# A change to a kernel

A Trainium2 kernel in raw Bass. Each change is traced through the code before it is run; then its result is given, and at the end why.

## The inputs

The reference program's inputs, by name, type and shape:

~~~text
L0_attn_x: float32 [4, 512, 256]
L0_attn_Wq: float32 [256, 256]
L0_attn_bq: float32 [256]
L0_attn_Wk: float32 [256, 256]
L0_attn_bk: float32 [256]
L0_attn_Wv: float32 [256, 256]
L0_attn_bv: float32 [256]
L0_attn_Wo: float32 [256, 256]
L0_attn_bo: float32 [256]
L0_ffn_ln_gamma: float32 [256]
L0_ffn_ln_beta: float32 [256]
L0_ffn_spline_bases: float32 [64, 4, 16]
L0_ffn_spline_slopes: float32 [64, 4, 16]
L0_ffn_output_scale: float32 [64]
~~~

## The kernel

This version passes the check below. Parts that the changes do not touch are left out, as marked.

~~~python
from contextlib import ExitStack
import concourse.bass as bass
from concourse import mybir
F32 = mybir.dt.float32
F32R = mybir.dt.float32r
BF16 = mybir.dt.bfloat16
ALU = mybir.AluOpType
ACT = mybir.ActivationFunctionType
AX = mybir.AxisListType
P = 128
NB, SEQ, F = 4, 512, 256
T = SEQ // P
NT = NB * T
KC = F // P
H, DH = 4, 64
UB = H * T
NU = NB * UB
NTILE, DS, GRID = 64, 4, 16
NCL = 8
EPS = 1e-5
FAR = 1e38
MAGIC = 1.5 * 2.0 ** 23
TW = 2 * DS * GRID + 1 + 2 * DS
TG, TS, TGA, TBE = 0, DS * GRID, 2 * DS * GRID, 2 * DS * GRID + 1
TBT = TBE + DS
CW = P + KC * NTILE + NTILE + GRID
GROUPS = [(n, 2) for n in range(0, NT - 2, 2)] + [(NT - 2, 1), (NT - 1, 1)]
GT = 2
CHUNKS = [(0, NT // 2), (NT // 2, NT // 2)]
TURN, WEIGH = 3, 4
NS = 3
PREP_PE = [("xt0", -12), ("xt1", -11), ("q0", -10), ("k0", -8), ("q1", -7), ("k1", -5), ("va", -4), ("vb", -3)]
FIRST_PREP_PE = [("xt0", -12), ("xt1", -11), ("q0", -10), ("k0", -9), ("q1", -8), ("k1", 0), ("va", 1), ("vb", 2)]
X_STATS, X_NORM = (-16, -15), (-14, -13)
POST_PE = [("ft", 1), ("o", 3), ("yt", 10), ("key", 12), ("oht", 14), ("ga", 15)]
NORM, O_COPY, ATTN_STATS, RESIDUAL, X1_STATS, YN, CHOOSE, PICKED, EXTREMES = 1, 4, 5, 7, 8, 10, 13, 15, 17
POST_ACT = {"ft": 2, "yt": 11, "oht": 15, "ga": 16}
def base_slot(j):
    n, size = GROUPS[j]
    return (n + size) * H - 1 + WEIGH
def prep_slots(b):
    return [(name, UB * b + at) for name, at in (FIRST_PREP_PE if b == 0 else PREP_PE)]
def all_fills():
    fills = [(at, name, b) for b in range(NB) for name, at in prep_slots(b)]
    fills += [(base_slot(j) + at, name, j) for j in range(len(GROUPS)) for name, at in POST_PE]
    return sorted(fills, key=lambda f: f[0])
FILLS = all_fills()
ORDER = {(name, i): at for at, (_, name, i) in enumerate(FILLS)}
LAST_SLOT = base_slot(len(GROUPS) - 1) + EXTREMES
def bank_of(name, i):
    return ORDER[name, i] % 2
def filled_count(name, i):
    return ORDER[name, i] // 2 + 1
def on_dve(g):
    return g % 4 == 3
def sandwich(nc, x, wq, bq, wk, bk, wv, bv, wo, bo, gamma, beta, bases, slopes, oscale, consts, out):
    with ExitStack() as ctx:
        def sb(name, shape, dt=F32):
            return ctx.enter_context(nc.sbuf_tensor(name, shape, dt))
        def sem(name):
            return ctx.enter_context(nc.semaphore(name))
        x_in = sb("x_in", [P, NT, F])
        x1 = sb("x1", [P, NT, F])
        xn = sb("xn", [P, T, F])
        xnT_hi, xnT_lo = sb("xnT_hi", [P, KC, SEQ], F32R), sb("xnT_lo", [P, KC, SEQ], F32R)
        W = {n: sb("w" + n, [P, KC, F]) for n in "qkvo"}
# ... lines 67 to 77 left out
        V = sb("V", [P, 2, T, H, DH + 1])
# ... lines 79 to 83 left out
        featsT = sb("featsT", [P, GT, KC, P])
        attn = sb("attn", [P, GT, F])
        yn = sb("yn", [P, GT, F])
        signT = sb("signT", [P, KC, GT * P], BF16)
        route = sb("route", [P, KC, NTILE], BF16)
        slp = sb("slp", [P, KC, GRID])
        ssum = sb("ssum", [P, KC])
        ssgn = sb("ssgn", [P, KC])
        keys = sb("keys", [P, GT, NTILE])
        kmax = sb("kmax", [P, GT])
        onehot = sb("onehot", [P, NT, NTILE], BF16)
        onehotT = sb("onehotT", [NTILE, NT, P], BF16)
        table = sb("table", [NTILE, TW])
        table_rest = sb("table_rest", [NTILE, TW])
        table_b = [sb(f"table_b{i}", [NTILE, TW], BF16) for i in range(3)]
        G = sb("G", [P, NT, TW])
        pick = sb("pick", [P, GT, F])
        far = sb("far", [P, 2, GT, NTILE])
        nsl = sb("nsl", [P, NT, DS])
        xsl = sb("xsl", [P, NT, DS])
        tmn = sb("tmn", [P, 2, GT])
        acc = sb("acc", [P, 2, NTILE])
        st6 = sb("st6", [P, T, 6])
        st6a = sb("st6a", [P, GT, 6])
        st61 = sb("st61", [P, GT, 6])
        mvx = sb("mvx", [P, T, 2])
        rx = sb("rx", [P, T])
        mva = sb("mva", [P, NT, 2])
        ra = sb("ra", [P, NT])
# ... lines 113 to 144 left out
        psS = [ctx.enter_context(nc.psum_tensor(f"psS{i}", [P, SEQ], F32)) for i in range(NS)]
        psT = ctx.enter_context(nc.psum_tensor("psT", [P, SEQ], F32))
        psV = [ctx.enter_context(nc.psum_tensor(f"psV{i}", [P, SEQ], F32)) for i in range(2)]
        psX = [ctx.enter_context(nc.psum_tensor(f"psX{i}", [P, SEQ], F32)) for i in range(2)]
# ... lines 149 to 161 left out
        x_stats, x_rstd, xn_ready = sem("x_stats"), sem("x_rstd"), sem("xn_ready")
# ... lines 163 to 169 left out
        o_copied, a_stats, a_rstd, x1_stats, x1_scale = (sem("o_copied"), sem("a_stats"), sem("a_rstd"),
                                                         sem("x1_stats"), sem("x1_scale"))
        yn_ready, sign_ready, key_copied, onehot_ready = (sem("yn_ready"), sem("sign_ready"),
                                                          sem("key_copied"), sem("onehot_ready"))
        onehotT_ready, picked, gathered = sem("onehotT_ready"), sem("picked"), sem("gathered")
        nsl_ready = sem("nsl_ready")
        acc_ready, accT_ready, tmm_ready, lohi_filled = (sem("acc_ready"), sem("accT_ready"),
                                                         sem("tmm_ready"), sem("lohi_filled"))
# ... lines 178 to 180 left out
                                                     sem("res_ready"))
        dve_chain, pool_chain = sem("dve_chain"), sem("pool_chain")
        def copied_out(name, i):
            return {"xt0": (xnT_ready, 2 * i + 1), "xt1": (xnT_ready, 2 * i + 2),
                    "q0": (qk_ready, 4 * i + 1), "k0": (qk_ready, 4 * i + 2),
                    "q1": (qk_ready, 4 * i + 3), "k1": (qk_ready, 4 * i + 4),
                    "va": (v_ready, 2 * i + 1), "vb": (v_ready, 2 * i + 2),
                    "ft": (featsT_ready, i + 1), "o": (o_copied, i + 1), "yt": (sign_ready, i + 1),
                    "key": (key_copied, i + 1), "oht": (onehotT_ready, i + 1), "ga": (gathered, i + 1)}[name]
        def run(attention, tasks, turned_weights=lambda s: None):
            tasks = sorted(tasks, key=lambda task: task[0])
            for s in range(min(0, tasks[0][0]), max(LAST_SLOT, NU + WEIGH) + 1):
                if s >= 0:
                    attention(s)
                for at, step, args in tasks:
                    if at == s:
                        step(*args)
                if s >= 0:
                    turned_weights(s)
        def prep(name, emit, later=1):
            return [(at + later, emit, (b,)) for b in range(NB) for n, at in prep_slots(b) if n == name]
        def post(at, emit):
            return [(base_slot(j) + at, emit, (j,)) for j in range(len(GROUPS))]
        class Chain:
            def __init__(self, eng, s):
                self.eng, self.s, self.n = eng, s, 0
            def __call__(self, ins):
                self.n += 1
                ins.then_inc(self.s, 1)
                self.eng.wait_ge(self.s, self.n)
        def spread(eng, n):
            return eng.tensor_tensor(put[:, n, :].rearrange("p (n j) -> p n j", j=DS),
                                     onehot[:, n, :].unsqueeze(2).broadcast_to([P, NTILE, DS]),
                                     delta[:, n:n + 1, :].broadcast_to([P, NTILE, DS]), ALU.mult)
        def by_pool(n):
            return n % 3 == 2
        block = ctx.enter_context(nc.Block())
        @block.sync
        def _(sp):
            def load_x(b):
                sp.dma_start(x_in[:, T * b:T * b + T], x[b].rearrange("(p t) f -> p t f", t=T)).then_inc(x_loaded, 16)
            load_x(0)
            for n, w in (("q", wq), ("k", wk), ("v", wv)):
# ... lines 224 to 237 left out
            for b in range(1, NB):
                sp.wait_ge(x_loaded, 16 * b)
                load_x(b)
            for b in range(NB):
                for i in range(2):
                    sp.wait_ge(res_ready, 2 * b + i + 1)
                    sp.dma_start(out[b].rearrange("(p t) f -> p t f", t=T)[:, 2 * i:2 * i + 2],
                                 res[:, T * b + 2 * i:T * b + 2 * i + 2]).then_inc(stored, 16)
            sp.wait_ge(stored, 16 * 2 * NB)
        @block.gpsimd
        def _(pool):
            chain = Chain(pool, pool_chain)
            def x_scale(b):
                pool.wait_ge(x_stats, b + 1)
                chain(pool.tensor_scalar(vt[0][:, 0:T], mvx[:, :, 1], EPS, None, ALU.add))
                pool.tensor_tensor(rx[:], vt[0][:, 0:T], mhalf[:, 0:T], ALU.pow).then_inc(x_rstd, 1)
            def attn_scale(j):
                n, size = GROUPS[j]
                r = slice(n, n + size)
                pool.wait_ge(a_stats, j + 1)
                chain(pool.tensor_scalar(vt[1][:, r], mva[:, r, 1], EPS, None, ALU.add))
                pool.tensor_tensor(ra[:, r], vt[1][:, r], mhalf[:, r], ALU.pow).then_inc(a_rstd, 1)
            def yn_scale(j):
                n, size = GROUPS[j]
                r = slice(n, n + size)
                pool.wait_ge(x1_stats, j + 1)
                chain(pool.tensor_scalar(vt[2][:, r], mv1[:, r, 1], 1.0 + EPS, EPS * EPS, ALU.mult, ALU.add))
                chain(pool.tensor_tensor(r12[:, r], vt[2][:, r], mhalf[:, r], ALU.pow))
                chain(pool.tensor_scalar(nm1[:, r], mv1[:, r, 0], -1.0, None, ALU.mult))
                pool.tensor_tensor(nb12[:, r], nm1[:, r], r12[:, r], ALU.mult).then_inc(x1_scale, 1)
            def later_scales(j):
                n, size = GROUPS[j]
                r = slice(n, n + size)
                chain(pool.tensor_scalar(vt[3][:, r], mv1[:, r, 1], EPS, None, ALU.add))
                chain(pool.tensor_tensor(r1[:, r], vt[3][:, r], mhalf[:, r], ALU.pow))
                chain(pool.tensor_tensor(vt[4][:, r], r1[:, r], r1[:, r], ALU.mult))
                chain(pool.tensor_tensor(vy[:, r], vt[4][:, r], mv1[:, r, 1], ALU.mult))
                chain(pool.tensor_scalar(vt[3][:, r], vy[:, r], EPS, None, ALU.add))
                pool.tensor_tensor(sy[:, r], vt[3][:, r], phalf[:, r], ALU.pow).then_inc(scales_ready, 1)
            def pick_features(j):
                n, size = GROUPS[j]
                pool.wait_ge(onehot_ready, j + 1)
                for i in range(size):
                    ins = pool.tensor_tensor(pick[:, i, :].rearrange("p (n j) -> p n j", j=DS),
                                             yn[:, i, :].rearrange("p (n j) -> p n j", j=DS),
                                             onehot[:, n + i, :].unsqueeze(2).broadcast_to([P, NTILE, DS]),
                                             ALU.mult)
                ins.then_inc(picked, 1)
            pool.memset(V[:, :, :, :, DH:DH + 1], 1.0).then_inc(ones_set, 1)
            pool.memset(phalf[:], 0.5)
            chain(pool.memset(mhalf[:], -0.5))
            def split_table(_):
                pool.wait_ge(table_loaded, 16 * 5)
                chain(pool.tensor_copy(table_b[0][:], table[:]))
                chain(pool.tensor_tensor(table_rest[:], table[:], table_b[0][:], ALU.subtract))
                chain(pool.tensor_copy(table_b[1][:], table_rest[:]))
                pool.tensor_tensor(table_b[2][:], table_rest[:], table_b[1][:],
                                   ALU.subtract).then_inc(table_ready, 1)
            run(lambda s: None,
                [(UB * b + X_STATS[1], x_scale, (b,)) for b in range(NB)] + [(0, split_table, (0,))]
                + post(ATTN_STATS, attn_scale) + post(X1_STATS, yn_scale) + post(X1_STATS, later_scales)
                + post(CHOOSE, pick_features))
            for k, (n0, size) in enumerate(CHUNKS):
                r = slice(n0, n0 + size)
                pool.wait_ge(var3_ready, k + 1)
                pool.tensor_tensor(r3[:, r], s2[:, r], mhalf[:, r], ALU.pow).then_inc(r3_ready, 1)
            for k, (n0, size) in enumerate(CHUNKS):
                pool.wait_ge(c_ready, k + 1)
                for n in range(n0, n0 + size):
                    if by_pool(n):
                        spread(pool, n).then_inc(put_ready, 1)
        @block.scalar
        def _(act):
            def await_fill(name, i):
                act.wait_ge(filled[bank_of(name, i)], filled_count(name, i))
                return psX[bank_of(name, i)]
            def xn_turned(c):
                def step(b):
                    ps = await_fill(f"xt{c}", b)
                    act.copy(xnT_hi[:, c, :], ps[:]).then_inc(xnT_hi_ready, 1)
                return step
            def projected(name, m):
                def step(b):
                    ps = await_fill(f"{name}{m}", b)
                    i, hi = (0, q_hi) if name == "q" else (1, k_hi)
                    act.activation(hi[:, b % 2, m, :], ps[:], ACT.Identity, bias=bias_qk[:, i, m:m + 1],
                                   scale=1.0).then_inc(qk_hi_ready, 1)
                return step
            def feats_turned(j):
                size = GROUPS[j][1]
                ps = await_fill("ft", j)
                act.copy(featsT[:, 0:size].rearrange("p t c q -> p (t c q)"),
                         ps[:, 0:size * F]).then_inc(featsT_ready, 1)
            def normalize_y(j):
                n, size = GROUPS[j]
                act.wait_ge(x1_scale, j + 1)
                if j >= 1:
                    act.wait_ge(picked, j)
                for i in range(size):
                    ins = act.activation(yn[:, i, :], x1[:, n + i, :], ACT.Identity,
                                         bias=nb12[:, n + i:n + i + 1], scale=r12[:, n + i:n + i + 1])
                ins.then_inc(yn_ready, 1)
            def signs(j):
                size = GROUPS[j][1]
                ps = await_fill("yt", j)
                for c in range(KC):
                    ins = act.activation(signT[:, c, 0:size * P], ps[:, c * GT * P:c * GT * P + size * P],
                                         ACT.Sign, bias=gbT[:, 1, c:c + 1], scale=gbT[:, 0, c:c + 1])
                ins.then_inc(sign_ready, 1)
            def onehot_turned(j):
                n, size = GROUPS[j]
                ps = await_fill("oht", j)
                act.copy(onehotT[:, n:n + size, :].rearrange("q n p -> q (n p)"),
                         ps[0:NTILE, :].bitcast(BF16)[:, 0:size * P]).then_inc(onehotT_ready, 1)
            def rows_gathered(j):
                n, size = GROUPS[j]
                ps = await_fill("ga", j)
                act.copy(G[:, n:n + size, :].rearrange("p n w -> p (n w)"),
                         ps[:, 0:size * TW]).then_inc(gathered, 1)
            def exp(g):
                act.wait_ge(max_ready, g + 1)
                if g >= 4:
                    act.wait_ge(turned, g - 3)
                act.activation(probs[:, g % 4, :], psS[g % NS][:], ACT.Exp, bias=nmax[:, g % 8:g % 8 + 1],
                               scale=1.0).then_inc(probs_ready, 1)
            def copy_turned(g):
                act.wait_ge(turned, g + 1)
                if g >= 4:
                    act.wait_ge(pv_done, g - 3)
                act.copy(probsT[:, g % 4, :], psT[:]).then_inc(turned_act, 1)
            def attention(s):
                if s < NU:
                    exp(s)
            def turned_weights(s):
                if 0 <= s - TURN < NU and not on_dve(s - TURN):
                    copy_turned(s - TURN)
# ... lines 374 to 379 left out
            act.mul(bias_qk[:, 1, :], bqk[:, 1, :], 1.0).then_inc(bias_ready, 1)
            for n, f in (("q", 0.5), ("k", 1.0), ("v", 1.0)):
                act.wait_ge(w_loaded[n], 16)
                act.mul(W_hi[n][:], W[n][:], f).then_inc(w_hi_ready[n], 1)
            act.wait_ge(bias_ready, 1)
            def slope_signs(_):
                act.wait_ge(ssum_ready, 1)
                act.activation(ssgn[:], ssum[:], ACT.Sign).then_inc(ssgn_ready, 1)
                act.wait_ge(gbT_loaded, 32)
            tasks = post(POST_ACT["ft"], feats_turned) + post(YN, normalize_y) + post(POST_ACT["yt"], signs)
            tasks += post(POST_ACT["oht"], onehot_turned) + post(POST_ACT["ga"], rows_gathered)
            tasks += prep("xt0", xn_turned(0)) + prep("xt1", xn_turned(1))
            for m in range(KC):
                tasks += prep(f"q{m}", projected("q", m)) + prep(f"k{m}", projected("k", m))
            tasks += [(1, slope_signs, (0,))]
            run(attention, tasks, turned_weights)
            for k, (n0, size) in enumerate(CHUNKS):
                act.wait_ge(c_ready, k + 1)
                for n in range(n0, n0 + size):
                    act.activation(rows_b[:, n, :], x1[:, n, :], ACT.Identity, bias=c0[:, n:n + 1],
                                   scale=c1[:, n:n + 1]).then_inc(rows_ready, 1)
        @block.vector
        def _(dve):
            chain = Chain(dve, dve_chain)
            def await_fill(name, i):
                dve.wait_ge(filled[bank_of(name, i)], filled_count(name, i))
                return psX[bank_of(name, i)]
            def aggregate(mean_var, six, count, done):
                for t in range(count):
                    ins = dve.bn_aggr(mean_var(t), six[:, t, :])
                ins.then_inc(done, 1)
            def x_statistics(b, i):
                if i == 0:
                    dve.wait_ge(x_loaded, 16 * (b + 1))
                for t in (2 * i, 2 * i + 1):
                    ins = dve.bn_stats(st6[:, t, :], x_in[:, T * b + t, :])
                if i == 1:
                    chain(ins)
                    aggregate(lambda t: mvx[:, t, :], st6, T, x_stats)
            def x_norm(b, i):
                dve.wait_ge(x_rstd, b + 1)
                for t in (2 * i, 2 * i + 1):
                    ins = dve.tensor_scalar(xn[:, t, :], x_in[:, T * b + t, :], mvx[:, t, 0:1],
                                            rx[:, t:t + 1], ALU.subtract, ALU.mult)
                ins.then_inc(xn_ready, 1)
            def xn_low(c):
                def step(b):
                    ps = await_fill(f"xt{c}", b)
                    dve.wait_ge(xnT_hi_ready, 2 * b + c + 1)
                    dve.tensor_tensor(xnT_lo[:, c, :], ps[:], xnT_hi[:, c, :], ALU.subtract).then_inc(xnT_ready, 1)
                return step
            def projected_low(name, m):
                def step(b):
                    ps = await_fill(f"{name}{m}", b)
                    i, hi, lo = (0, q_hi, q_lo) if name == "q" else (1, k_hi, k_lo)
                    dve.wait_ge(qk_hi_ready, 4 * b + 2 * m + i + 1)
                    dve.scalar_tensor_tensor(out=lo[:, b % 2, m, :], in0=ps[:], scalar=bias_qk[:, i, m:m + 1],
                                             in1=hi[:, b % 2, m, :], op0=ALU.add,
                                             op1=ALU.subtract).then_inc(qk_ready, 1)
                return step
            def values(name, t0):
                def step(b):
                    ps = await_fill(name, b)
                    for t in (t0, t0 + 1):
                        ins = dve.tensor_tensor(
                            V[:, b % 2, t, :, 0:DH],
                            ps[:, (t - t0) * F:(t - t0 + 1) * F].rearrange("p (h d) -> p h d", h=H),
                            bv_rows[:].rearrange("p (h d) -> p h d", h=H), ALU.add)
                    ins.then_inc(v_ready, 1)
                return step
            def row_max(g):
                dve.wait_ge(scores_ready, g + 1)
                dve.tensor_reduce(nmax[:, g % 8:g % 8 + 1], psS[g % NS][:], AX.X, ALU.max,
                                  negate=True).then_inc(max_ready, 1)
            def copy_turned(g):
                dve.wait_ge(turned, g + 1)
                if g >= 4:
                    dve.wait_ge(pv_done, g - 3)
                dve.tensor_copy(probsT[:, g % 4, :], psT[:]).then_inc(turned_dve, 1)
            def head_norm(n):
                dve.wait_ge(pv_done, H * n + H)
                o = psV[n % 2][:, 0:H * (DH + 1)].rearrange("p (h d) -> p h d", h=H)
                chain(dve.reciprocal(rsum[:, n % 2, :], o[:, :, DH]))
                at = next(n - n0 for n0, size in GROUPS if n0 <= n < n0 + size)
                dve.tensor_tensor(feats[:, at, :].rearrange("p (h d) -> p h d", h=H), o[:, :, 0:DH],
                                  rsum[:, n % 2, :].unsqueeze(2).broadcast_to([P, H, DH]),
                                  ALU.mult).then_inc(feats_ready, 1)
            def attn_copy(j):
                size = GROUPS[j][1]
                ps = await_fill("o", j)
                if j >= 1:
                    dve.wait_ge(x1_ready, j)
                dve.tensor_tensor(attn[:, 0:size, :], ps[:, 0:size * F].rearrange("p (t f) -> p t f", t=size),
                                  bo_rows[:].unsqueeze(1).broadcast_to([P, size, F]),
                                  ALU.add).then_inc(o_copied, 1)
            def attn_statistics(j):
                n, size = GROUPS[j]
                dve.wait_ge(o_copied, j + 1)
                for t in range(size):
                    ins = dve.bn_stats(st6a[:, t, :], attn[:, t, :])
                chain(ins)
                aggregate(lambda t: mva[:, n + t, :], st6a, size, a_stats)
            def residual(j):
                n, size = GROUPS[j]
                dve.wait_ge(a_rstd, j + 1)
                for i in range(size):
                    ins = dve.scalar_tensor_tensor(out=x1[:, n + i, :], in0=attn[:, i, :],
                                                   scalar=ra[:, n + i:n + i + 1], in1=x_in[:, n + i, :],
                                                   op0=ALU.mult, op1=ALU.add)
                ins.then_inc(x1_ready, 1)
            def x1_statistics(j):
                n, size = GROUPS[j]
                dve.wait_ge(x1_ready, j + 1)
                for t in range(size):
                    ins = dve.bn_stats(st61[:, t, :], x1[:, n + t, :])
                chain(ins)
                aggregate(lambda t: mv1[:, n + t, :], st61, size, x1_stats)
            def choose(j):
                n, size = GROUPS[j]
                ps = await_fill("key", j)
                ks = keys[:, 0:size, :]
                dve.tensor_tensor(ks, ps[:, 0:size * NTILE].rearrange("p (t n) -> p t n", t=size),
                                  tie.unsqueeze(1).broadcast_to([P, size, NTILE]), ALU.add).then_inc(key_copied, 1)
                dve.wait_ge(key_copied, j + 1)
                chain(dve.tensor_reduce(kmax[:, 0:size], ks, AX.X, ALU.max))
                dve.tensor_tensor(onehot[:, n:n + size, :], ks,
                                  kmax[:, 0:size].unsqueeze(2).broadcast_to([P, size, NTILE]),
                                  ALU.is_equal).then_inc(onehot_ready, 1)
                dve.wait_ge(onehot_ready, j + 1)
                dve.tensor_scalar(far[:, j % 2, 0:size, :], onehot[:, n:n + size, :], -2 * FAR, FAR, ALU.mult, ALU.add)
            def picked_features(j):
                n, size = GROUPS[j]
                dve.wait_ge(picked, j + 1)
                dve.tensor_reduce(nsl[:, n:n + size, :], pick[:, 0:size, :].rearrange("p t (n j) -> p t j n", j=DS),
                                  AX.X, ALU.add).then_inc(nsl_ready, 1)
            def extremes(j):
                n, size = GROUPS[j]
                r = slice(n, n + size)
                dve.wait_ge(nsl_ready, j + 1)
                dve.wait_ge(gathered, j + 1)
                chain(dve.tensor_tensor(xsl[:, r, :], nsl[:, r, :], G[:, r, TBE:TBE + DS], ALU.mult))
                chain(dve.tensor_tensor(xsl[:, r, :], xsl[:, r, :], G[:, r, TBT:TBT + DS], ALU.add))
                dve.tensor_reduce(tmn[:, 0, 0:size], xsl[:, r, :], AX.X, ALU.min)
                chain(dve.tensor_reduce(tmn[:, 1, 0:size], xsl[:, r, :], AX.X, ALU.max, negate=True))
                for t in range(size):
                    for e in range(2):
                        ins = dve.scalar_tensor_tensor(out=acc[:, e, :], in0=far[:, j % 2, t, :],
                                                       scalar=tmn[:, e, t:t + 1], in1=acc[:, e, :],
                                                       op0=ALU.max, op1=ALU.min)
                    if n + t < NT - 1:
                        chain(ins)
                    else:
                        ins.then_inc(acc_ready, 1)
            def attention(s):
                if s < NU:
                    row_max(s)
            def turned_weights(s):
                if 0 <= s - TURN < NU and on_dve(s - TURN):
                    copy_turned(s - TURN)
            def low_parts(_):
                for n, f in (("q", 0.5), ("k", 1.0), ("v", 1.0)):
                    dve.wait_ge(w_loaded[n], 16)
                    dve.wait_ge(w_hi_ready[n], 1)
                    dve.scalar_tensor_tensor(out=W_lo[n][:].rearrange("p c f -> p (c f)"),
                                             in0=W[n][:].rearrange("p c f -> p (c f)"), scalar=f,
                                             in1=W_hi[n][:].rearrange("p c f -> p (c f)"),
                                             op0=ALU.mult, op1=ALU.subtract).then_inc(w_lo_ready[n], 1)
                dve.wait_ge(bias_ready, 1)
                dve.wait_ge(bv_loaded, 16)
            def route_signs(_):
                dve.wait_ge(slp_loaded, 16)
                dve.tensor_reduce(ssum[:], slp[:], AX.X, ALU.add).then_inc(ssum_ready, 1)
                dve.wait_ge(consts_loaded, 16)
                dve.tensor_copy(ident_b[:], ident).then_inc(ident_b_ready, 1)
                dve.wait_ge(bo_loaded, 16)
            def route_matrix(_):
                dve.wait_ge(ssgn_ready, 1)
                for c in range(KC):
                    ins = dve.tensor_scalar(route[:, c, :], rmask[:, c, :], ssgn[:, c:c + 1], None, ALU.mult)
                ins.then_inc(route_ready, 1)
            dve.memset(acc[:], FAR)
            tasks = [(H * n + H - 1 + WEIGH + NORM, head_norm, (n,)) for n in range(NT)]
            tasks += post(O_COPY, attn_copy) + post(ATTN_STATS, attn_statistics)
            tasks += post(RESIDUAL, residual) + post(X1_STATS, x1_statistics)
            tasks += post(CHOOSE, choose) + post(PICKED, picked_features) + post(EXTREMES, extremes)
            tasks += [(X_STATS[1], low_parts, (0,)), (0, route_signs, (0,)), (1, route_matrix, (0,))]
            tasks += [(UB * b + X_STATS[i], x_statistics, (b, i)) for b in range(NB) for i in range(2)]
            tasks += [(UB * b + X_NORM[i], x_norm, (b, i)) for b in range(NB) for i in range(2)]
            tasks += prep("xt0", xn_low(0)) + prep("xt1", xn_low(1))
            for m in range(KC):
                tasks += prep(f"q{m}", projected_low("q", m)) + prep(f"k{m}", projected_low("k", m))
            tasks += prep("va", values("va", 0)) + prep("vb", values("vb", 2))
            run(attention, tasks, turned_weights)
            dve.wait_ge(accT_ready, 1)
            chain(dve.tensor_reduce(tmm[:], psT[0:NTILE, 0:2 * P].rearrange("p (e n) -> p e n", e=2),
                                    AX.X, ALU.min))
            chain(dve.tensor_copy(tmm_b[0][:], tmm[:]))
            chain(dve.tensor_tensor(tmm_rest[:], tmm[:], tmm_b[0][:], ALU.subtract))
            chain(dve.tensor_copy(tmm_b[1][:], tmm_rest[:]))
            dve.tensor_tensor(tmm_b[2][:], tmm_rest[:], tmm_b[1][:], ALU.subtract).then_inc(tmm_ready, 1)
            dve.wait_ge(lohi_filled, 1)
            chain(dve.tensor_copy(lohi[:], psS[0][:, 0:2 * NT].rearrange("p (n e) -> p n e", e=2)))
            chain(dve.scalar_tensor_tensor(out=rden[:], in0=lohi[:, :, 1], scalar=-1.0,
                                           in1=lohi[:, :, 0], op0=ALU.mult, op1=ALU.subtract))
            chain(dve.tensor_scalar(rden[:], rden[:], 1e-8, None, ALU.add))
            dve.reciprocal(rden[:], rden[:])
            chain(dve.tensor_tensor(u16[:], xsl[:], lohi[:, :, 0].unsqueeze(2).broadcast_to([P, NT, DS]),
# ... lines 587 to 594 left out
            def evaluate(k, n0, size):
# ... lines 596 to 622 left out
                dve.scalar_tensor_tensor(out=s2[:, r], in0=s2[:, r], scalar=EPS, in1=c0[:, r],
                                         op0=ALU.add, op1=ALU.subtract).then_inc(var3_ready, 1)
            def constants(k, n0, size):
                r = slice(n0, n0 + size)
                dve.wait_ge(r3_ready, k + 1)
                dve.tensor_tensor(delta[:, r, :], delta[:, r, :],
                                  r3[:, r].unsqueeze(2).broadcast_to([P, size, DS]), ALU.mult)
                chain(dve.tensor_tensor(c1[:, r], r1[:, r], r3[:, r], ALU.mult))
                dve.tensor_tensor(s1[:, r], s1[:, r], r3[:, r], ALU.mult)
                dve.tensor_tensor(s2[:, r], mva[:, r, 0], ra[:, r], ALU.mult)
                chain(dve.tensor_tensor(c0[:, r], nm1[:, r], c1[:, r], ALU.mult))
                chain(dve.tensor_tensor(c0[:, r], c0[:, r], s1[:, r], ALU.subtract))
                chain(dve.tensor_tensor(c0[:, r], c0[:, r], s2[:, r], ALU.subtract))
                dve.tensor_scalar(c1[:, r], c1[:, r], 1.0, None, ALU.add).then_inc(c_ready, 1)
            def finish(n0, size):
                for n in range(n0, n0 + size):
                    if not by_pool(n):
                        spread(dve, n).then_inc(put_dve, 1)
                for n in range(n0, n0 + size):
# ... lines 642 to 647 left out
                    if n % 2:
                        ins.then_inc(res_ready, 1)
            dve.wait_ge(scales_ready, len(GROUPS))
            for k, (n0, size) in enumerate(CHUNKS):
                evaluate(k, n0, size)
# ... lines 653 to 656 left out
        def _(pe):
            def fill(name, emit, source):
                def step(i):
                    at = ORDER[name, i]
                    if at >= 2:
                        pe.wait_ge(*copied_out(FILLS[at - 2][1], FILLS[at - 2][2]))
                    pe.wait_ge(*source(i))
                    emit(psX[at % 2], i).then_inc(filled[at % 2], 1)
                return step
            def turn_xn(c):
                def emit(ps, b):
                    for t in range(T):
                        ins = pe.transpose(ps[:, t * P:(t + 1) * P], xn[:, t, c * P:(c + 1) * P], ident)
                    return ins
                return emit
            def parts(out, a_hi, a_lo, b_hi, b_lo, first, last):
                pe.matmul(out, a_hi, b_lo, start=first, stop=False)
                pe.matmul(out, a_lo, b_hi, start=False, stop=False)
                return pe.matmul(out, a_hi, b_hi, start=False, stop=last)
            def project(name, m):
                cols = slice(m * P, (m + 1) * P)
                def emit(ps, b):
                    if b == 0 and m == 0:
                        pe.wait_ge(w_lo_ready[name], 1)
                    for c in range(KC):
                        ins = parts(ps[:], W_hi[name][:, c, cols], W_lo[name][:, c, cols],
                                    xnT_hi[:, c, :], xnT_lo[:, c, :], c == 0, c == KC - 1)
                    return ins
                return emit
            def project_v(t0):
                def emit(ps, b):
                    if b == 0 and t0 == 0:
                        pe.wait_ge(w_lo_ready["v"], 1)
                    for t in (t0, t0 + 1):
                        rows = slice(t * P, (t + 1) * P)
                        for c in range(KC):
                            ins = parts(ps[:, (t - t0) * F:(t - t0 + 1) * F], xnT_hi[:, c, rows],
                                        xnT_lo[:, c, rows], W_hi["v"][:, c, :], W_lo["v"][:, c, :],
                                        c == 0, c == KC - 1)
                    return ins
                return emit
            def turn_feats(ps, j):
                for i in range(GROUPS[j][1]):
                    for c in range(KC):
                        ins = pe.transpose(ps[:, i * F + c * P:i * F + (c + 1) * P],
                                           feats[:, i, c * P:(c + 1) * P], ident)
                return ins
            def project_o(ps, j):
                if j == 0:
                    pe.wait_ge(w_loaded["o"], 16)
                for i in range(GROUPS[j][1]):
                    for c in range(KC):
                        ins = pe.matmul(ps[:, i * F:(i + 1) * F], featsT[:, i, c, :], W["o"][:, c, :],
                                        start=(c == 0), stop=(c == KC - 1))
                return ins
            def turn_yn(ps, j):
                for c in range(KC):
                    for i in range(GROUPS[j][1]):
                        ins = pe.transpose(ps[:, (c * GT + i) * P:(c * GT + i + 1) * P],
                                           yn[:, i, c * P:(c + 1) * P], ident)
                return ins
            def key_sums(ps, j):
                if j == 0:
                    pe.wait_ge(route_ready, 1)
                for i in range(GROUPS[j][1]):
                    for c in range(KC):
                        ins = pe.matmul(ps[:, i * NTILE:(i + 1) * NTILE], signT[:, c, i * P:(i + 1) * P],
                                        route[:, c, :], start=(c == 0), stop=(c == KC - 1))
                return ins
            def turn_onehot(ps, j):
                n, size = GROUPS[j]
                if j == 0:
                    pe.wait_ge(ident_b_ready, 1)
                for i in range(size):
                    ins = pe.transpose(ps[0:NTILE, :].bitcast(BF16)[:, i * P:(i + 1) * P],
                                       onehot[:, n + i, :], ident_b[:])
                return ins
            def gather_rows(ps, j):
                n, size = GROUPS[j]
                if j == 0:
                    pe.wait_ge(table_ready, 1)
                for i in range(size):
                    for k in (2, 1, 0):
                        ins = pe.matmul(ps[:, i * TW:(i + 1) * TW], onehotT[:, n + i, :], table_b[k][:],
                                        start=(k == 2), stop=(k == 0))
                return ins
            def scores(g):
                b, h, t = g // UB, g % H, g % UB // H
                if t == 0 and h % 2 == 0:
                    pe.wait_ge(qk_ready, 4 * b + h + 2)
                if g >= NS:
                    pe.wait_ge(probs_ready, g - NS + 1)
                rows = slice(DH * (h % 2), DH * (h % 2) + DH)
                m, qs = h // 2, slice(t * P, (t + 1) * P)
                parts(psS[g % NS][:], q_hi[rows, b % 2, m, qs], q_lo[rows, b % 2, m, qs],
                      k_hi[rows, b % 2, m, :], k_lo[rows, b % 2, m, :], True, True).then_inc(scores_ready, 1)
            def copied(g):
                if on_dve(g):
                    pe.wait_ge(turned_dve, g // 4 + 1)
                else:
                    pe.wait_ge(turned_act, (g + 1) - (g + 1) // 4)
            def transposes(g):
                pe.wait_ge(probs_ready, g + 1)
                if g >= 1:
                    copied(g - 1)
                for k in range(T):
                    ins = pe.transpose(psT[:, k * P:(k + 1) * P], probs[:, g % 4, k * P:(k + 1) * P], ident)
                ins.then_inc(turned, 1)
            def weighted(g):
# ... lines 766 to 775 left out
                ins.then_inc(pv_done, 1)
            def attention(s):
                if s < NU:
                    scores(s)
                if 0 <= s - WEIGH < NU:
                    weighted(s - WEIGH)
                if 0 <= s - TURN < NU:
                    transposes(s - TURN)
            def by_batch(s, per):
                return lambda b: (s, per * (b + 1))
            def by_group(s):
                return lambda j: (s, j + 1)
            steps = {
                "xt0": fill("xt0", turn_xn(0), by_batch(xn_ready, 2)),
                "xt1": fill("xt1", turn_xn(1), by_batch(xn_ready, 2)),
                "va": fill("va", project_v(0), by_batch(xnT_ready, 2)),
                "vb": fill("vb", project_v(2), by_batch(xnT_ready, 2)),
                "ft": fill("ft", turn_feats, lambda j: (feats_ready, sum(GROUPS[j]))),
                "o": fill("o", project_o, by_group(featsT_ready)),
                "yt": fill("yt", turn_yn, by_group(yn_ready)),
                "key": fill("key", key_sums, by_group(sign_ready)),
                "oht": fill("oht", turn_onehot, by_group(onehot_ready)),
                "ga": fill("ga", gather_rows, by_group(onehotT_ready)),
            }
            for m in range(KC):
                for name in "qk":
                    steps[f"{name}{m}"] = fill(f"{name}{m}", project(name, m), by_batch(xnT_ready, 2))
            pe.wait_ge(consts_loaded, 16)
            pe.wait_ge(ones_set, 1)
            run(attention, [(at, steps[name], (i,)) for at, name, i in FILLS])
            pe.wait_ge(acc_ready, 1)
            for e in range(2):
                ins = pe.transpose(psT[0:NTILE, e * P:(e + 1) * P], acc[:, e, :], ident)
            ins.then_inc(accT_ready, 1)
            pe.wait_ge(tmm_ready, 1)
            for n in range(NT):
                for k in (2, 1, 0):
                    ins = pe.matmul(psS[0][:, 2 * n:2 * n + 2], onehotT[:, n, :], tmm_b[k][:],
                                    start=(k == 2), stop=(k == 0))
            ins.then_inc(lohi_filled, 1)
_INS = ["L0_attn_x", "L0_attn_Wq", "L0_attn_bq", "L0_attn_Wk", "L0_attn_bk", "L0_attn_Wv", "L0_attn_bv",
        "L0_attn_Wo", "L0_attn_bo", "L0_ffn_ln_gamma", "L0_ffn_ln_beta", "L0_ffn_spline_bases",
        "L0_ffn_spline_slopes", "L0_ffn_output_scale"]
def shape_constants(np):
    c = np.zeros((P, CW), np.float32)
    c[:, 0:P] = np.eye(P)
    feature = np.arange(KC)[None, :, None] * P + np.arange(P)[:, None, None]
    tile = np.arange(NTILE)[None, None, :]
    mask = (1024 * (feature // (F // NCL) == tile // (NTILE // NCL)) + 8 * (feature // DS == tile))
    c[:, P:P + KC * NTILE] = mask.reshape(P, KC * NTILE)
    n = np.arange(NTILE)
    c[:, P + KC * NTILE:P + KC * NTILE + NTILE] = 128 * (NCL - 1 - n // NCL) + (NCL - 1 - n % NCL)
    c[:, P + KC * NTILE + NTILE:] = np.arange(GRID)
    return c
def kernel(**inputs):
# ... lines 831 to 836 left out
    args = [nc.dram_tensor(n, a.shape, mybir.dt.from_np(a.dtype), kind="ExternalInput").ap()
            for n, a in arrays.items()]
    args.append(nc.dram_tensor("out_dram", (NB, SEQ, F), F32, kind="ExternalOutput").ap())
# ... lines 840 to 843 left out
~~~

## The check

Each version is built for the chip and then run in the instruction-level simulator with its race detector on. The run must end, and the outputs must be finite and agree with the reference within bounds. A version can fail by a data race, a semaphore race, a deadlock, NaN or inf, wrong values, a read of memory that it has not written, or a refusal by the build. The simulator fills memory that was never written with NaN and refuses most reads of bytes that still belong to an earlier tile.

## Change 1, to the kernel above

~~~diff
--- before.py
+++ after.py
@@ -29,24 +29,29 @@
 CHUNKS = [(0, NT // 2), (NT // 2, NT // 2)]
 TURN, WEIGH = 3, 4
 NS = 3
-PREP_PE = [("xt0", -12), ("xt1", -11), ("q0", -10), ("k0", -8), ("q1", -7), ("k1", -5), ("va", -4), ("vb", -3)]
-FIRST_PREP_PE = [("xt0", -12), ("xt1", -11), ("q0", -10), ("k0", -9), ("q1", -8), ("k1", 0), ("va", 1), ("vb", 2)]
+PREP = {"xt0": -12, "xt1": -11, "q0": -10, "k0": -8, "q1": -7, "k1": -5, "va": -4, "vb": -3}
+FIRST_PREP = {"xt0": -12, "xt1": -11, "q0": -10, "k0": -9, "q1": -8, "k1": 0, "va": 1, "vb": 2}
 X_STATS, X_NORM = (-16, -15), (-14, -13)
-POST_PE = [("ft", 1), ("o", 3), ("yt", 10), ("key", 12), ("oht", 14), ("ga", 15)]
-NORM, O_COPY, ATTN_STATS, RESIDUAL, X1_STATS, YN, CHOOSE, PICKED, EXTREMES = 1, 4, 5, 7, 8, 10, 13, 15, 17
-POST_ACT = {"ft": 2, "yt": 11, "oht": 15, "ga": 16}
+FILLING = ("ft", "o", "yt", "key", "oht", "ga")
+POST = {"ft": 1, "o": 3, "stats": 5, "residual": 7, "x1_stats": 8, "yn": 10, "yt": 10, "key": 12,
+        "oht": 14, "ga": 15, "picked": 15, "later": 16, "extremes": 17}
+LATE_POST = {"ft": 1, "o": 2, "stats": 3, "residual": 4, "x1_stats": 4, "yn": 4, "yt": 4, "key": 5,
+             "oht": 6, "ga": 7, "picked": 7, "later": 8, "extremes": 8}
+N_LATE = 3
 def base_slot(j):
     n, size = GROUPS[j]
     return (n + size) * H - 1 + WEIGH
-def prep_slots(b):
-    return [(name, UB * b + at) for name, at in (FIRST_PREP_PE if b == 0 else PREP_PE)]
+def post_slot(name, j):
+    at = base_slot(j) + (POST if j < len(GROUPS) - N_LATE else LATE_POST)[name]
+    return max(at, post_slot(name, j - 1)) if j else at
 def all_fills():
-    fills = [(at, name, b) for b in range(NB) for name, at in prep_slots(b)]
-    fills += [(base_slot(j) + at, name, j) for j in range(len(GROUPS)) for name, at in POST_PE]
+    fills = [(UB * b + at, name, b) for b in range(NB) for name, at in (PREP if b else FIRST_PREP).items()]
+    fills += [(post_slot(name, j), name, j) for j in range(len(GROUPS)) for name in FILLING]
     return sorted(fills, key=lambda f: f[0])
 FILLS = all_fills()
 ORDER = {(name, i): at for at, (_, name, i) in enumerate(FILLS)}
-LAST_SLOT = base_slot(len(GROUPS) - 1) + EXTREMES
+OTHERS = len(FILLS)
+LAST_SLOT = post_slot("extremes", len(GROUPS) - 1)
 def bank_of(name, i):
     return ORDER[name, i] % 2
 def filled_count(name, i):
@@ -97,7 +102,7 @@
         table_rest = sb("table_rest", [NTILE, TW])
         table_b = [sb(f"table_b{i}", [NTILE, TW], BF16) for i in range(3)]
         G = sb("G", [P, NT, TW])
-        pick = sb("pick", [P, GT, F])
+        pick = sb("pick", [P, 2, GT, F])
         far = sb("far", [P, 2, GT, NTILE])
         nsl = sb("nsl", [P, NT, DS])
         xsl = sb("xsl", [P, NT, DS])
@@ -187,20 +192,26 @@
                     "va": (v_ready, 2 * i + 1), "vb": (v_ready, 2 * i + 2),
                     "ft": (featsT_ready, i + 1), "o": (o_copied, i + 1), "yt": (sign_ready, i + 1),
                     "key": (key_copied, i + 1), "oht": (onehotT_ready, i + 1), "ga": (gathered, i + 1)}[name]
-        def run(attention, tasks, turned_weights=lambda s: None):
-            tasks = sorted(tasks, key=lambda task: task[0])
+        def run(attention, tasks, turned_weights=lambda s: None, evacuate_first=False):
+            tasks = sorted(tasks, key=lambda task: task[:2])
             for s in range(min(0, tasks[0][0]), max(LAST_SLOT, NU + WEIGH) + 1):
+                now = [task for task in tasks if task[0] == s]
+                first = [task for task in now if evacuate_first and task[1] < OTHERS]
+                for _, _, step, i in first:
+                    step(i)
                 if s >= 0:
                     attention(s)
-                for at, step, args in tasks:
-                    if at == s:
-                        step(*args)
+                for task in now:
+                    if task not in first:
+                        task[2](task[3])
                 if s >= 0:
                     turned_weights(s)
-        def prep(name, emit, later=1):
-            return [(at + later, emit, (b,)) for b in range(NB) for n, at in prep_slots(b) if n == name]
-        def post(at, emit):
-            return [(base_slot(j) + at, emit, (j,)) for j in range(len(GROUPS))]
+        def evacuate(name, emit):
+            return [(at + 1, ORDER[name, i], emit, i) for at, filled_by, i in FILLS if filled_by == name]
+        def at_slot(s, emit, i=0):
+            return [(s, OTHERS, emit, i)]
+        def post(name, emit):
+            return [(post_slot(name, j), OTHERS, emit, j) for j in range(len(GROUPS))]
         class Chain:
             def __init__(self, eng, s):
                 self.eng, self.s, self.n = eng, s, 0
@@ -251,6 +262,13 @@
                 pool.wait_ge(x_stats, b + 1)
                 chain(pool.tensor_scalar(vt[0][:, 0:T], mvx[:, :, 1], EPS, None, ALU.add))
                 pool.tensor_tensor(rx[:], vt[0][:, 0:T], mhalf[:, 0:T], ALU.pow).then_inc(x_rstd, 1)
+            def x_norm(at):
+                b, i = at
+                pool.wait_ge(x_rstd, b + 1)
+                for t in (2 * i, 2 * i + 1):
+                    ins = pool.tensor_scalar(xn[:, t, :], x_in[:, T * b + t, :], mvx[:, t, 0:1],
+                                             rx[:, t:t + 1], ALU.subtract, ALU.mult)
+                ins.then_inc(xn_ready, 1)
             def attn_scale(j):
                 n, size = GROUPS[j]
                 r = slice(n, n + size)
@@ -277,8 +295,10 @@
             def pick_features(j):
                 n, size = GROUPS[j]
                 pool.wait_ge(onehot_ready, j + 1)
+                if j >= 2:
+                    pool.wait_ge(nsl_ready, j - 1)
                 for i in range(size):
-                    ins = pool.tensor_tensor(pick[:, i, :].rearrange("p (n j) -> p n j", j=DS),
+                    ins = pool.tensor_tensor(pick[:, j % 2, i, :].rearrange("p (n j) -> p n j", j=DS),
                                              yn[:, i, :].rearrange("p (n j) -> p n j", j=DS),
                                              onehot[:, n + i, :].unsqueeze(2).broadcast_to([P, NTILE, DS]),
                                              ALU.mult)
@@ -293,10 +313,14 @@
                 chain(pool.tensor_copy(table_b[1][:], table_rest[:]))
                 pool.tensor_tensor(table_b[2][:], table_rest[:], table_b[1][:],
                                    ALU.subtract).then_inc(table_ready, 1)
-            run(lambda s: None,
-                [(UB * b + X_STATS[1], x_scale, (b,)) for b in range(NB)] + [(0, split_table, (0,))]
-                + post(ATTN_STATS, attn_scale) + post(X1_STATS, yn_scale) + post(X1_STATS, later_scales)
-                + post(CHOOSE, pick_features))
+            tasks = at_slot(0, split_table)
+            for b in range(NB):
+                tasks += at_slot(UB * b + X_STATS[1], x_scale, b)
+                for i in range(2):
+                    tasks += at_slot(UB * b + X_NORM[i], x_norm, (b, i))
+            tasks += post("stats", attn_scale) + post("x1_stats", yn_scale) + evacuate("key", pick_features)
+            tasks += post("later", later_scales)
+            run(lambda s: None, tasks)
             for k, (n0, size) in enumerate(CHUNKS):
                 r = slice(n0, n0 + size)
                 pool.wait_ge(var3_ready, k + 1)
@@ -386,13 +410,13 @@
                 act.wait_ge(ssum_ready, 1)
                 act.activation(ssgn[:], ssum[:], ACT.Sign).then_inc(ssgn_ready, 1)
                 act.wait_ge(gbT_loaded, 32)
-            tasks = post(POST_ACT["ft"], feats_turned) + post(YN, normalize_y) + post(POST_ACT["yt"], signs)
-            tasks += post(POST_ACT["oht"], onehot_turned) + post(POST_ACT["ga"], rows_gathered)
-            tasks += prep("xt0", xn_turned(0)) + prep("xt1", xn_turned(1))
+            tasks = evacuate("xt0", xn_turned(0)) + evacuate("xt1", xn_turned(1))
             for m in range(KC):
-                tasks += prep(f"q{m}", projected("q", m)) + prep(f"k{m}", projected("k", m))
-            tasks += [(1, slope_signs, (0,))]
-            run(attention, tasks, turned_weights)
+                tasks += evacuate(f"q{m}", projected("q", m)) + evacuate(f"k{m}", projected("k", m))
+            tasks += evacuate("ft", feats_turned) + post("yn", normalize_y) + evacuate("yt", signs)
+            tasks += evacuate("oht", onehot_turned) + evacuate("ga", rows_gathered)
+            tasks += at_slot(1, slope_signs)
+            run(attention, tasks, turned_weights, evacuate_first=True)
             for k, (n0, size) in enumerate(CHUNKS):
                 act.wait_ge(c_ready, k + 1)
                 for n in range(n0, n0 + size):
@@ -408,7 +432,8 @@
                 for t in range(count):
                     ins = dve.bn_aggr(mean_var(t), six[:, t, :])
                 ins.then_inc(done, 1)
-            def x_statistics(b, i):
+            def x_statistics(at):
+                b, i = at
                 if i == 0:
                     dve.wait_ge(x_loaded, 16 * (b + 1))
                 for t in (2 * i, 2 * i + 1):
@@ -416,12 +441,6 @@
                 if i == 1:
                     chain(ins)
                     aggregate(lambda t: mvx[:, t, :], st6, T, x_stats)
-            def x_norm(b, i):
-                dve.wait_ge(x_rstd, b + 1)
-                for t in (2 * i, 2 * i + 1):
-                    ins = dve.tensor_scalar(xn[:, t, :], x_in[:, T * b + t, :], mvx[:, t, 0:1],
-                                            rx[:, t:t + 1], ALU.subtract, ALU.mult)
-                ins.then_inc(xn_ready, 1)
             def xn_low(c):
                 def step(b):
                     ps = await_fill(f"xt{c}", b)
@@ -510,7 +529,7 @@
             def picked_features(j):
                 n, size = GROUPS[j]
                 dve.wait_ge(picked, j + 1)
-                dve.tensor_reduce(nsl[:, n:n + size, :], pick[:, 0:size, :].rearrange("p t (n j) -> p t j n", j=DS),
+                dve.tensor_reduce(nsl[:, n:n + size, :], pick[:, j % 2, 0:size, :].rearrange("p t (n j) -> p t j n", j=DS),
                                   AX.X, ALU.add).then_inc(nsl_ready, 1)
             def extremes(j):
                 n, size = GROUPS[j]
@@ -558,17 +577,20 @@
                     ins = dve.tensor_scalar(route[:, c, :], rmask[:, c, :], ssgn[:, c:c + 1], None, ALU.mult)
                 ins.then_inc(route_ready, 1)
             dve.memset(acc[:], FAR)
-            tasks = [(H * n + H - 1 + WEIGH + NORM, head_norm, (n,)) for n in range(NT)]
-            tasks += post(O_COPY, attn_copy) + post(ATTN_STATS, attn_statistics)
-            tasks += post(RESIDUAL, residual) + post(X1_STATS, x1_statistics)
-            tasks += post(CHOOSE, choose) + post(PICKED, picked_features) + post(EXTREMES, extremes)
-            tasks += [(X_STATS[1], low_parts, (0,)), (0, route_signs, (0,)), (1, route_matrix, (0,))]
-            tasks += [(UB * b + X_STATS[i], x_statistics, (b, i)) for b in range(NB) for i in range(2)]
-            tasks += [(UB * b + X_NORM[i], x_norm, (b, i)) for b in range(NB) for i in range(2)]
-            tasks += prep("xt0", xn_low(0)) + prep("xt1", xn_low(1))
+            tasks = []
+            for n in range(NT):
+                tasks += at_slot(H * n + H + WEIGH, head_norm, n)
+            tasks += evacuate("o", attn_copy) + post("stats", attn_statistics)
+            tasks += post("residual", residual) + post("x1_stats", x1_statistics)
+            tasks += evacuate("key", choose) + post("picked", picked_features) + post("extremes", extremes)
+            tasks += at_slot(X_STATS[1], low_parts) + at_slot(0, route_signs) + at_slot(1, route_matrix)
+            for b in range(NB):
+                for i in range(2):
+                    tasks += at_slot(UB * b + X_STATS[i], x_statistics, (b, i))
+            tasks += evacuate("xt0", xn_low(0)) + evacuate("xt1", xn_low(1))
             for m in range(KC):
-                tasks += prep(f"q{m}", projected_low("q", m)) + prep(f"k{m}", projected_low("k", m))
-            tasks += prep("va", values("va", 0)) + prep("vb", values("vb", 2))
+                tasks += evacuate(f"q{m}", projected_low("q", m)) + evacuate(f"k{m}", projected_low("k", m))
+            tasks += evacuate("va", values("va", 0)) + evacuate("vb", values("vb", 2))
             run(attention, tasks, turned_weights)
             dve.wait_ge(accT_ready, 1)
             chain(dve.tensor_reduce(tmm[:], psT[0:NTILE, 0:2 * P].rearrange("p (e n) -> p e n", e=2),
@@ -802,7 +824,7 @@
                     steps[f"{name}{m}"] = fill(f"{name}{m}", project(name, m), by_batch(xnT_ready, 2))
             pe.wait_ge(consts_loaded, 16)
             pe.wait_ge(ones_set, 1)
-            run(attention, [(at, steps[name], (i,)) for at, name, i in FILLS])
+            run(attention, [(at, ORDER[name, i], steps[name], i) for at, name, i in FILLS])
             pe.wait_ge(acc_ready, 1)
             for e in range(2):
                 ins = pe.transpose(psT[0:NTILE, e * P:(e + 1) * P], acc[:, e, :], ident)
~~~

### Trace

1. The diff, hunk by hunk.
- Tables: `PREP`, `POST`, `LATE_POST`, `N_LATE`, `post_slot` and `OTHERS` replace the old slot lists. They touch the fill order of `psX` and the `filled` counts.
- `pick` becomes `[P, 2, GT, F]`.
- `run` sorts by `task[:2]` and can put evacuations before attention (ACT only). `evacuate`, `at_slot` and `post` build the tasks.
- Pool gains `x_norm` (reads `mvx`, `rx`, `x_in`; writes `xn`; increments `xn_ready`). DVE loses it.
- `pick_features` waits on `nsl_ready` and uses `pick[:, j % 2]`; `picked_features` reads it.
- `later_scales` moves to "later". ACT, DVE and PE task lists are rebuilt.

2. Slots. `GROUPS` has 9 entries; late ones are j=6,7,8, with bases 59, 63, 67.
- j=5 (base 51): ft52 o54 stats56 res58 x1s59 yn/yt61 key63 oht65 ga/picked66 later67 ext68.
- j=6: ft60 o61 stats62 res/x1s/yn/yt63 key64 oht65 ga/picked66 later67, ext max(67,68)=68.
- j=7: ft64 o65 stats66 res to yt67 key68 oht69 ga/picked70 later/ext71.
- j=8: ft68 o69 stats70 res to yt71 key72 oht73 ga/picked74 later/ext75.

`LAST_SLOT` is 75, and the last evacuation (ga8) is at 75, so `run` reaches every task. The max keeps each name from going back in j, and where two groups share a slot insertion order keeps them in order, so counts such as `sign_ready, i + 1` hold.

3. Fill tail: ft6, yt5, o6, key5, yt6, key6, ft7, oht5, oht6, o7, ga5, ga6, yt7, key7, ft8, oht7, o8, ga7, yt8, key8, oht8, ga8. Each waits for the one two places before it. Three fills in one slot would make PE wait for an evacuation one slot later, and DVE begins that slot with `row_max(s)`, which needs PE's next `scores`. Does that occur while s < 64? Slots 20, 21, 22, 25, 28, 29 hold two each (prep plus post), and the 36 to 45 range repeats the pattern. The only triple is 65 (oht5, oht6, o7), where `if s < NU` leaves no `row_max`.

4. Slot 65. oht5 needs `key_copied` 7 from DVE's `choose(6)` at 65, which needs only key6. oht6 needs `onehot_ready` 7 and `featsT_ready` 8 (ACT evacuation at 65). o7 needs `onehotT_ready` 6, from ACT at 66. ACT reaches 66 after `copy_turned(62)`, which waits for `transposes(62)`; PE issues that in `attention(65)` before its fills. No cycle.

5. Slot 63. Does `normalize_y(6)` block for ever? It waits for `picked` 6, from `pick_features(5)` in Pool slot 64, a later slot than ACT's own. That waits for `onehot_ready` 6 from DVE's `choose(5)` at 64, which waits for key5, filled by PE at 63 before yt6. DVE's slot 63 holds `row_max(63)` (scores already issued), `residual(6)` and `x1_statistics(6)`; their `a_rstd` comes from Pool slot 62. Pool's `yn_scale(6)` at 63 depends on DVE slot 63. So DVE and Pool both reach 64 without ACT, whose `exp(63)` preceded `normalize_y(6)`. PE's yt6 then gets `yn_ready` 7.

6. Slots 66 to 75. DVE 66 does `attn_copy(7)` (o7 filled, `x1_ready` 7 met), statistics, `picked_features(5)` and `(6)` (`picked` 7 from Pool 65), then `copy_turned(63)` with `transposes(63)` from PE 66. yt7 waits for `gathered` 6 (ACT 67, first) and `yn_ready` 8, with the scale chain DVE 66, Pool 66, DVE 67, Pool 67. ft8 needs `feats_ready` 16 from `head_norm(15)` at 68, after `weighted(63)` at PE 67. `extremes(5)` and `(6)` at 68 have `gathered` 7 from ACT 67. j=8 repeats this with single fills. It ends.

7. Same-slot order elsewhere. Evacuations on ACT now precede `exp(s)`. They need PE slot s-1 only; `scores(s)` needs `probs_ready` s-2, which is `exp(s-3)`. Pool 24 now runs `pick_features(0)` before `attn_scale(1)`; `choose(0)` on DVE precedes `attn_statistics(1)` there, and needs nothing from Pool. `low_parts` still precedes `x_statistics(0,1)` at -15, by insertion order.

8. `xn` moved to Pool: can it overwrite `xn` while PE transposes the previous batch? The removed DVE code had this order from `xn_low`'s wait. Pool's `x_scale(b)` does `pool.wait_ge(x_stats, b + 1)`; DVE posts that at slot 16b-15, after `xn_low(1)` of b-1 at 16(b-1)-10 waited for `filled`. For b=1 these are slots 1 and -10. PE is therefore finished.

9. The reverse: DVE's `bn_aggr` of b+1 rewrites `mvx`, which Pool's `x_norm(b)` reads. DVE got past `xn_low(b)`, whose fill waited for `xn_ready` 2(b+1), so the reads are over. `rx` and `vt[0]` are rewritten only after that `x_stats`. `rx` is read after `pool.wait_ge(x_rstd, b + 1)`, a real wait on Pool's own producer. `x_in` arrives through DVE's `x_loaded` wait, carried by `x_stats`. Removing DVE's `x_rstd` wait leaves `st6` covered by the same chain.

10. `xn_ready` is posted only on the second of two tensor_scalars. The Trainium skill's GPSIMD page says an instruction completes only once all eight cores have, while each core takes its share in order; so the earlier one is done too. All its operands are fp32 SBUF with [P,1] scalars. PSUM is not touched.

11. `pick`: the write at j reuses the half read by `picked_features(j-2)`, whose increment makes `nsl_ready` j-1, exactly the wait. j=2 waits 1; j=8 waits 7, posted at DVE 66. `picked_features` uses the same half.

12. Other single buffers in the compressed tail. `yn`: `picked` j covers Pool, and through `onehot_ready`, key and signs it also covers PE's turn. `signT`: signs(6) waits for yt6, queued behind key5; matmuls complete in order. `featsT`: ft7 is behind o6. `feats`: `head_norm(14)` at 64 follows `attn_copy(6)` at 62, itself behind ft6. `far[1]`: `extremes(5)` at 68 precedes `choose(7)` at 69. `far[0]`: `extremes(6)` at 68 precedes `choose(8)` at 73. `st6a` and `st61` chain before aggregation.

13. `psX`: each refill waits for the count matching `FILLS[at - 2]`, and consumers wait for `filled_count` from the same order. Each semaphore keeps one incrementing engine; `xn_ready` simply changes owner.

14. `later_scales` at +16 reads `mv1` after `yn_scale(j)` waited on `x1_stats`; DVE still waits for all nine `scales_ready`.

15. Space: `pick` grows 2 KiB per partition. Several allocations are left out, so the total cannot be formed. `weighted` is partly left out; its slot is unchanged.

16. Weighing. No cycle or unordered access appeared. The riskiest new access is Pool's write of `xn`, closed by `pool.wait_ge(x_stats, b + 1)` through DVE's earlier `await_fill`; the tightest wait is `normalize_y(6)` on `picked`, closed by DVE slot 64 needing nothing from ACT. The remaining doubt is space and unseen lines. The forecast is a pass.

Verdict before the run: it passes the check (chance of passing: 86 in 100).

### Result

The version passed the check.

## Why change 1 passed

A near version failed with a data race:

~~~text
RaceCondition: Single-core race (core 0)
READ(pick) without proper synchronization with prior op WRITE(pick) which is Pool instruction #121, but this READ is only synchronized with Pool instructions through #120.
Prior Instruction I-302 :  PL TensorTensor wait:S[onehot_ready]>=7 out=[dt.float32@pick_set:[[512, 128], [1, 256]]] in=[dt.float32@yn_set:[[512, 128], [1, 256]], dt.bfloat16@onehot_set+768:[[1024, 128], [1, 64], [0, 4]]] op=AluOpType.mult 
Current Instruction I-1578 : DVE TensorReduce wait:S[picked]>=6 out=[dt.float32@nsl_set+40:[[64, 128], [1, 8]]] in=[dt.float32@pick_set:[[512, 128], [256, 2], [1, 4], [4, 64]]] op=AluOpType.add axis=AxisListType.X  update:S[nsl_ready]++1
~~~

From that version to this one:

~~~diff
--- before.py
+++ after.py
@@ -103,5 +103,5 @@
         table_b = [sb(f"table_b{i}", [NTILE, TW], BF16) for i in range(3)]
         G = sb("G", [P, NT, TW])
-        pick = sb("pick", [P, GT, F])
+        pick = sb("pick", [P, 2, GT, F])
         far = sb("far", [P, 2, GT, NTILE])
         nsl = sb("nsl", [P, NT, DS])
@@ -296,6 +296,8 @@
                 n, size = GROUPS[j]
                 pool.wait_ge(onehot_ready, j + 1)
+                if j >= 2:
+                    pool.wait_ge(nsl_ready, j - 1)
                 for i in range(size):
-                    ins = pool.tensor_tensor(pick[:, i, :].rearrange("p (n j) -> p n j", j=DS),
+                    ins = pool.tensor_tensor(pick[:, j % 2, i, :].rearrange("p (n j) -> p n j", j=DS),
                                              yn[:, i, :].rearrange("p (n j) -> p n j", j=DS),
                                              onehot[:, n + i, :].unsqueeze(2).broadcast_to([P, NTILE, DS]),
@@ -528,5 +530,5 @@
                 n, size = GROUPS[j]
                 dve.wait_ge(picked, j + 1)
-                dve.tensor_reduce(nsl[:, n:n + size, :], pick[:, 0:size, :].rearrange("p t (n j) -> p t j n", j=DS),
+                dve.tensor_reduce(nsl[:, n:n + size, :], pick[:, j % 2, 0:size, :].rearrange("p t (n j) -> p t j n", j=DS),
                                   AX.X, ALU.add).then_inc(nsl_ready, 1)
             def extremes(j):
~~~

The tightest spot is `pick` where the late groups close up. `choose(6)` runs in DVE slot 65 and raises `onehot_ready` to 7, so Pool may start `pick_features(6)`. DVE reads group 5's `pick` only in slot 66, at the head of `picked_features(5)`.

The two halves keep that right: `pick[:, j % 2, ...]` puts group 6 in half 0 and group 5 in half 1. `pool.wait_ge(nsl_ready, j - 1)` holds write j until `picked_features(j - 2)` has finished; with these slots DVE's order gives that already, since `choose(j)` comes after `picked_features(j - 2)` and Pool waits for its `onehot_ready`.

The near version had one `pick` and no such wait. Its message names exactly this pair: the Pool write waits `onehot_ready` >= 7 with onehot offset 768 = 12 × 64, group 6's first tile. The DVE read waits `picked` >= 6 and writes nsl at +40 = 10 × 4, group 5. The read was ordered only through Pool #120, while the write is #121.

In the kernel before the change one `pick` was enough. `picked_features(j)` stood before `choose(j + 1)` on DVE (slots 74 and 76 for j=6, 78 and 80 for j=7), and Pool waited for the latter's `onehot_ready`. The rule comes from the code and the message: a buffer that another engine rewrites needs a wait that covers its last reader, for example on that reader or on a later compute instruction of its engine.

On a chip. No chip run of this version is shown, and a pass in the simulator leaves that open.

The trace in hindsight. The forecast was right. Step 11 decided it: same half at j-2, and the wait value j-1, recounted as 1 at j=2 and 7 at j=8. It did not say why one `pick` without a wait on its reader is not enough: write 6 becomes free in slot 65, before the read of group 5 in slot 66.

Step 6 is false in "j=8 repeats this with single fills": ft8 shares slot 68 with key7, and o8 shares 69 with oht7. The order still holds, since each refill's evacuation precedes it.

Step 3's list of double slots leaves out slot 12 (va of batch 1, ft0). Step 14's +16 holds only for j up to 5; the last three groups run `later_scales` at +8. Step 16 ranked `xn` as riskiest; the near run points to `pick`.

The pass settles the open doubt on space, and that on the left-out parts in the simulator only.

To carry over. When a change compresses the slots of a pipeline over a shared scratch buffer, check for each buffer whether the next group's writer is released before the previous group's reader runs, and that the copies and the wait on the reader's semaphore match.
